# A change to a kernel

A Trainium2 kernel in raw Bass. Each change is traced through the code before it is run; then its result is given, and at the end why.

## The inputs

From the reference program:

~~~python
kernel_name = 'mk_adaln_ffn_d2_seqx_r4_f7fab0'
~~~

The reference program's inputs, by name, type and shape:

~~~text
x: float32 [8, 256, 256]
itok_B_0_2: int32 [8]
itok_B_0_8: int32 [8]
L0_cond_Wi0: float32 [5, 256, 1024]
L0_cond_Wi1: float32 [5, 256, 1024]
L0_cond_Wo: float32 [5, 1024, 256]
L0_cond_sWi0: float32 [256, 1024]
L0_cond_sWi1: float32 [256, 1024]
L0_cond_sWo: float32 [1024, 256]
L0_cond_g0: float32 [512, 256]
L0_cond_g1: float32 [256, 2]
L0_ffn_ln_gamma: float32 [256]
L0_ffn_ln_beta: float32 [256]
L0_ffn_router_w: float32 [8, 256]
L0_ffn_gate_up_w: float32 [8, 1024, 256]
L0_ffn_down_w: float32 [8, 256, 512]
L1_cond_W1: float32 [10, 256, 64]
L1_cond_b1: float32 [10, 64]
L1_cond_W2: float32 [10, 64, 256]
L1_cond_b2: float32 [10, 256]
L1_cond_gamma: float32 [10, 256]
L1_cond_beta: float32 [10, 256]
L1_ffn_w1: float32 [1024, 256]
L1_ffn_b1: float32 [1024]
L1_ffn_w2: float32 [256, 1024]
L1_ffn_b2: float32 [256]
~~~

## The kernel

This version passes the check below. Parts that the changes do not touch are left out, as marked.

~~~python
from contextlib import ExitStack
import numpy as np
import concourse.bass as bass
from concourse import mybir
P = 128
F32, F16, BF16, I32 = mybir.dt.float32, mybir.dt.float16, mybir.dt.bfloat16, mybir.dt.int32
ALU = mybir.AluOpType
ACT = mybir.ActivationFunctionType
AX = mybir.AxisListType.X
SX, SW = 16.0, 1024.0
SH = 256.0
SN, SE, SHE = 8.0, 256.0, 64.0
# ... lines 13 to 20 left out
def linker(eng, sem, base=0):
    n = [0]
    def link(ins, reg=None, met=None):
        n[0] += 1
        ins.then_inc(sem, 1)
        if reg is None:
            eng.wait_ge(sem, base + n[0])
        else:
            hold(eng, reg, sem, base + n[0], met)
    link.n = n
    return link
def build(nc, x, xT, itokA, itokC, Wi0, Wi1, Wo, sWi0, sWi1, sWo, g0, g1T, gamma0, beta0, routerT, guT, dnT,
          cW1, cb1T, cW2, cb2, cgammaT, cbetaT, w1T, b1T, w2T, b2, out):
    NB, S, D = x.shape
    TOK = NB * S
    NT = TOK // P
    TB = S // P
    KD = D // P
    NEA, _, F = Wi0.shape
    FC = F // P
    PAIRS = FC // 2
    NP = 2 * PAIRS
    E, _, F2 = guT.shape
    FE = F2 // 2
    KE = FE // P
    NL, _, A = cW1.shape
    TOPK = 2
    NBLK = (TOPK * TOK + E * (P - 1)) // P
    UNR = 3
# ... lines 50 to 56 left out
    PHASES = [(0, 9, 4), (9, 17, 6), (17, NBLK, NB)]
# ... lines 58 to 64 left out
    with ExitStack() as ctx:
# ... lines 66 to 69 left out
        def sem(name):
            return ctx.enter_context(nc.semaphore(name))
# ... lines 72 to 78 left out
        hid_hl = sb("hid_hl", [P, 2, 2, 2, S], F16)
# ... lines 80 to 99 left out
        itC = sb("itC", [1, NB], I32)
# ... lines 101 to 129 left out
        tab = book[:, 0:4 * NBLK]
        tab_i = tab.bitcast(I32)
        o = 4 * NBLK
        be_i, src_i = (book[0:1, o + n * NBLK:o + (n + 1) * NBLK].bitcast(I32) for n in range(2))
# ... lines 134 to 159 left out
        halves = [pb(f"psum_half{i}", [P, 4, 512]) for i in range(2)]
        pG = [halves[0][:, i, :] for i in range(2)]
        pL = [halves[0][:, 2 + i, :] for i in range(2)]
        pD = halves[1][:, 0:2, :]
        pM, pR = halves[1][:, 2, :], halves[1][:, 3, :]
# ... lines 165 to 177 left out
        up_done, dn_done = sem("up_done"), sem("dn_done")
# ... lines 179 to 248 left out
        def load_entry(sp, i, u):
# ... lines 250 to 253 left out
            sp.dma_start(tab[:, bass.ds(j * 4, 4)], place_dram[bass.ds(row, P), :]).then_inc(tab_in[u], 16)
# ... lines 255 to 265 left out
        def cond_sp(sp):
            sp.dma_start(itA[0:1, :], itokA.rearrange("(a n) -> a n", a=1)).then_inc(ids_in, 16)
            sp.dma_start(itC[0:1, :], itokC.rearrange("(a n) -> a n", a=1)).then_inc(ids_in, 16)
# ... lines 269 to 384 left out
        def norm_root(pool, g, lk):
# ... lines 386 to 389 left out
            nc.gpsimd.tensor_tensor(nmr, zero2, vpe, ALU.subtract).then_inc(rstd_done, 1)
# ... lines 391 to 398 left out
        def place_rows(pool, n):
            pool.wait_ge(pads_stored, 16)
            pool.wait_ge(placed, n + 1)
            nc.gpsimd.tensor_tensor(vals_i[:, :, 2:4], vals_i[:, :, 2:4],
                                    batch_rows[:, 0:1].unsqueeze(2).to_broadcast([P, GA, 2]), ALU.add).then_inc(pool_route, 1)
# ... lines 404 to 408 left out
        def cond_pool(pool, held, gather):
# ... lines 410 to 415 left out
            link(nc.gpsimd.affine_select(out=ident[:, :], in_=ident[:, :], compare_op=ALU.not_equal, fill=1.0,
                                         base=0, pattern=[[-1, P]], channel_multiplier=1))
            upper = xnT[:, 0, 0:P]
            link(nc.gpsimd.affine_select(out=upper, in_=ones[:, :], compare_op=ALU.is_gt, fill=0.0,
                                         base=0, pattern=[[1, P]], channel_multiplier=-1))
# ... lines 421 to 444 left out
            def iteration(i):
# ... lines 446 to 456 left out
                if i == NB - 1:
                    pool.wait_ge(xn_stored, 16 * PHASES[0][2])
                    pool.wait_ge(up_done, (NB - 1) * NP + PAIRS)
# ... lines 460 to 465 left out
        def move_out(act, dst, count):
            act.wait_ge(dn_done, count)
            nc.scalar.activation(dst[:, :, :], pD[:, :, 0:D], ACT.Copy, scale=1.0 / (SH * SW)).then_inc(ev_done, 1)
# ... lines 469 to 479 left out
        def cond_act(act):
            def early(n):
                src, hi, lo, scale = early_piece(n)
                act.wait_ge(early_arrived[n], 32 if EARLY[n][0] == "x" else 16)
                nc.scalar.activation(hi, src, ACT.Copy, scale=scale).then_inc(early_hi, 1)
            def iteration(i):
                first = isinstance(i, int) and i == 0
                for p in range(NP):
# ... lines 488 to 504 left out
                    for u in pieces_of(i)[p]:
                        src, hi, lo, scale, arrived, loads = conv_piece(u, i)
                        act.wait_ge(arrived, loads * 16)
                        if u == 2 and not first:
                            act.wait_ge(up_done, i * NP)
                        if u == 4 and not first:
                            act.wait_ge(dn_done, i * NP)
                        if u == 6 and first:
                            act.wait_ge(early_lo, 10)
                        nc.scalar.activation(hi, src, ACT.Copy, scale=scale).then_inc(conv_hi, 1)
                    act.wait_ge(h_done, n + 1)
                    if not (first and p < 2):
                        act.wait_ge(dn_done, n - 1)
                    nc.scalar.activation(hid_hl[:, q, 0], hid[:, :, :], ACT.Copy).then_inc(hh_done, 1)
# ... lines 519 to 531 left out
        def gate_dve(dve, held, slot, g, lk):
# ... lines 533 to 542 left out
            if slot == 2:
# ... lines 544 to 548 left out
                nc.vector.tensor_scalar(dl2, logit2, mx1, None, ALU.subtract).then_inc(dlt_done, 1)
# ... lines 550 to 565 left out
        def logits_dve(dve, g, lk):
# ... lines 567 to 572 left out
            v.tensor_tensor(lg, lg, m2.unsqueeze(2).to_broadcast([P, TB, E]), ALU.subtract).then_inc(shift_done, 1)
# ... lines 574 to 621 left out
        def table_dve(dve, step, phase, lk):
# ... lines 623 to 625 left out
            late = int(phase > 0)
            cmp, sel = (at[late][:, 0:n * E].rearrange("p (j e) -> p j e", e=E) for at in (cmp_at, sel_at))
            before = sel_at[late][:, 0:(E + 1) * E].rearrange("p (a e) -> p a e", e=E)
            by_j = iota_j[0:1, 0:n].unsqueeze(2).to_broadcast([1, n, E])
            def over_j(ap):
                return ap.unsqueeze(1).to_broadcast([1, n, E])
# ... lines 632 to 635 left out
            if step == "counts":
# ... lines 637 to 640 left out
                if phase:
                    lk(v.tensor_tensor(free_e, nbf_e, used[:, 0:E], ALU.subtract))
                    free = free_e
                lk(v.tensor_tensor(before, ecap[0:1, :].unsqueeze(2).to_broadcast([1, E + 1, E]),
                                   ecap[0:1, 0:E].unsqueeze(1).to_broadcast([1, E + 1, E]), ALU.is_gt))
                lk(v.tensor_tensor(before, before, free.unsqueeze(1).to_broadcast([1, E + 1, E]), ALU.mult))
                lk(v.tensor_reduce(from_e, before, AX, ALU.add))
                if phase:
                    lk(v.tensor_tensor(val_e, used, from_e, ALU.subtract))
# ... lines 650 to 659 left out
            if step == "blocks":
                exp_f = lg_row[:, 0:n]
                lk(v.tensor_tensor(cmp, over_j(from_e[:, 1:E + 1]), by_j, ALU.is_le))
                lk(v.tensor_tensor(step_e, val_e[:, 1:E + 1], val_e[:, 0:E], ALU.subtract))
                lk(v.tensor_tensor(sel, cmp, over_j(step_e), ALU.mult))
                lk(v.tensor_reduce(exp_f, cmp, AX, ALU.add))
                lk(v.tensor_scalar(be_i[:, first:end], exp_f, float(E - 1), None, ALU.min))
# ... lines 667 to 669 left out
        def cond_dve(dve, held, first_split):
            def early(n):
                src, hi, lo, scale = early_piece(n)
                dve.wait_ge(early_hi, n + 1)
                nc.vector.scalar_tensor_tensor(lo, src, scale, hi, ALU.mult, ALU.subtract).then_inc(early_lo, 1)
            for n in range(PRO):
                early(n)
            def iteration(i):
                first = isinstance(i, int) and i == 0
                second = isinstance(i, int) and i == 1
                last = isinstance(i, int) and i == NB - 1
                lk = linker(dve, dve_link, (i - 1) * DVE_LINKS)
                for p in range(NP):
                    n = i * NP + p
# ... lines 684 to 687 left out
                    nc.vector.scalar_tensor_tensor(hid[:, :, :], pL[q][:, :].rearrange("p (c s) -> p c s", c=2),
# ... lines 689 to 692 left out
                    def split():
                        dve.wait_ge(hh_done, n + 1)
                        nc.vector.tensor_tensor(hid_hl[:, q, 1], hid[:, :, :], hid_hl[:, q, 0],
                                                ALU.subtract).then_inc(hl_done, 1)
                    soon = p == PAIRS + 1 or (last and p == NP - 1)
# ... lines 698 to 701 left out
                    for u in pieces_of(i)[p]:
                        src, hi, lo, scale, arrived, loads = conv_piece(u, i)
                        dve.wait_ge(conv_hi, converted(i, u))
                        nc.vector.scalar_tensor_tensor(flat3(lo), src, scale, flat3(hi),
                                                       ALU.mult, ALU.subtract).then_inc(conv_lo, 1)
# ... lines 707 to 716 left out
                    if last and p == NP - 1:
# ... lines 718 to 732 left out
        def gate_pe(pe, held, step, g):
            if step == "columns":
# ... lines 735 to 739 left out
                for c in range(2 * KD):
                    src = (E_out if c < KD else S_out)[0:1, 0, (c % KD) * P:(c % KD + 1) * P]
                    last = nc.tensor.transpose(pR[:, c:c + 1], src, ident[0:1, 0:1])
                last.then_inc(gt_done, 1)
            if step == "hidden":
                pe.wait_ge(gprod_done, g + 1)
                nc.tensor.matmul(pR[:, 0:D], ones[:, :], gprod, start=True, stop=True).then_inc(hg_done, 1)
            if step == "transpose":
                pe.wait_ge(xn_ready, g + 1)
                for t in range(TB):
                    for k in range(KD):
                        last = nc.tensor.transpose(pM[:, k * S + t * P:k * S + (t + 1) * P],
                                                   XN[:, t, k * P:(k + 1) * P], ident[:, :])
                last.then_inc(xnt_done, 1)
            if step == "logits":
                pe.wait_ge(xnTc_done, g + 1)
                for t in range(TB):
                    for k in range(KD):
                        last = nc.tensor.matmul(pM[:, t * E:(t + 1) * E], xnT[:, k, t * P:(t + 1) * P],
# ... lines 759 to 781 left out
        def cond_pe(pe, held, first_rows):
            def up(i, p):
                q, s = p % 2, p // PAIRS
                n = i * NP + p
                if not (isinstance(i, int) and i == 0 and p < 2):
# ... lines 787 to 791 left out
                tok = bass.ds(i * S, S)
                for c in range(2):
                    f = slice((2 * (p % PAIRS) + c) * P, (2 * (p % PAIRS) + c + 1) * P)
                    for bank, j in ((pG[q], 0), (pL[q], 2)):
                        o = bank[:, c * S:(c + 1) * S]
                        wh, wl = ffn_w(s, j), ffn_w(s, j + 1)
                        for k in range(KD):
                            nc.tensor.matmul(o, wh[:, k, f], XTh[:, k, tok], start=(k == 0), stop=False)
                            nc.tensor.matmul(o, wh[:, k, f], XTl[:, k, tok], start=False, stop=False)
                            last = nc.tensor.matmul(o, wl[:, k, f], XTh[:, k, tok], start=False,
                                                    stop=(k == KD - 1))
                last.then_inc(up_done, 1)
            def down(i, p):
                q, s = p % 2, p // PAIRS
                n = i * NP + p
                pe.wait_ge(hl_done, n + 1)
                if p == 0 and not (isinstance(i, int) and i == 0):
                    pe.wait_ge(ev_done, i * 2)
                if p == PAIRS:
                    pe.wait_ge(ev_done, i * 2 + 1)
                    pe.wait_ge(conv_lo, converted(i, 4))
                if p == PAIRS + 2:
                    pe.wait_ge(conv_lo, converted(i, 5))
                woh, wol = ffn_w(s, 4), ffn_w(s, 5)
                for t in range(TB):
                    ts = slice(t * P, (t + 1) * P)
                    for c in range(2):
                        f = 2 * (p % PAIRS) + c
                        hh, hl = hid_hl[:, q, 0, c, ts], hid_hl[:, q, 1, c, ts]
                        nc.tensor.matmul(pD[:, t, 0:D], hh, woh[:, f, :],
                                         start=(p % PAIRS == 0 and c == 0), stop=False)
                        nc.tensor.matmul(pD[:, t, 0:D], hh, wol[:, f, :], start=False, stop=False)
                        last = nc.tensor.matmul(pD[:, t, 0:D], hl, woh[:, f, :], start=False,
                                                stop=(p % PAIRS == PAIRS - 1 and c == 1))
                last.then_inc(dn_done, 1)
            def iteration(i):
                first = isinstance(i, int) and i == 0
                second = isinstance(i, int) and i == 1
                for p in range(NP):
# ... lines 831 to 833 left out
                    if p >= LAG:
                        if first and p - LAG in (0, 2):
                            pe.wait_ge(early_lo, 8 + (p - LAG) // 2)
                        down(i, p - LAG)
                    elif not first:
                        down(i - 1, NP - LAG + p)
# ... lines 840 to 850 left out
            keep_warm(pe, pM, 14)
            pe.wait_ge(early_lo, 1)
            keep_warm(pe, pM, 6)
# ... lines 854 to 859 left out
            down(NB - 1, NP - 2)
            first_rows()
            down(NB - 1, NP - 1)
        mix = ffn_area[:, 0:12 * nw // 2].bitcast(F32)
        xg = [mix[:, u * D:(u + 1) * D] for u in range(UNR)]
        orow = [mix[:, (UNR + u) * D:(UNR + u + 1) * D] for u in range(UNR)]
# ... lines 866 to 873 stand in the diff
                             "hth_done", "htl_done", "dnb_done", "out_ready"))
        mix_link = sem("mix_link")
        NI = NBLK // UNR
        adapt = ffn_area[:, :].bitcast(F32)
        base = 2 * UNR * D + KD * P
        per = KD * A + D + 2 * KD
        aRows = adapt[:, base:base + NB * per].rearrange("p (b v) -> p b v", b=NB)
        aW1 = aRows[:, :, 0:KD * A].rearrange("p b (k a) -> p b k a", k=KD)
        aW2 = aRows[0:A + 1, :, KD * A:KD * A + D]
        aGam = aRows[:, :, KD * A + D:KD * A + D + KD]
        aBet = aRows[:, :, KD * A + D + KD:per]
        base += NB * per
        aB1 = adapt[0:A, base:base + NB]
# ... lines 887 to 892 stand in the diff
        aH = adapt[0:A + 1, base:base + S]
        assert base + S <= 12 * nw // 2, (base + S, 12 * nw // 2)
        X = stage[:, :, :].rearrange("p a b -> p (a b)").rearrange("p (n d) -> p n d", n=NT)
        w1_in = xt_area[:, 0:2 * KD * F].bitcast(F32).rearrange("p (k f) -> p k f", k=KD)
# ... lines 897 to 902 stand in the diff
        one_row = sem("one_row")
        rank_rows = moe_dram[0:TOPK * TOK, :].rearrange("(r b t p) d -> p b r t d", r=TOPK, t=TB, p=P)
        OWN = 2
        rank_in = [[sem(f"rank_in{b}_{r}") for r in range(TOPK)] for b in range(OWN)]
# ... lines 907 to 912 left out
        wq_link, wt_ready, wt_done, wd_ready, wd_done, w_scaled = (sem(n) for n in (
            "wq_link", "wt_ready", "wt_done", "wd_ready", "wd_done", "w_scaled"))
# ... lines 915 to 922 left out
        pW = pM
# ... lines 924 to 926 left out
        def top_of(dve, link, bank, n, top, diag, t_done, d_ready):
            dve.wait_ge(t_done, 1)
            link(nc.vector.tensor_reduce(top, bank[0:n, 0:P], AX, ALU.max))
            nc.vector.tensor_scalar(diag, ident[0:n, 0:n], top, None, ALU.mult).then_inc(d_ready, 1)
        def step_of(dve, link, bank, n, full, step, inv, d_done):
            dve.wait_ge(d_done, 1)
            link(nc.vector.tensor_copy(full, bank[:, P:P + n]))
            link(nc.vector.tensor_scalar(step, full, 1e-6, 1.0 / 127.0, ALU.max, ALU.mult))
            link(nc.vector.reciprocal(inv, step))
        def turn_max(pe, part, bank, n, t_ready, t_done):
            pe.wait_ge(t_ready, 1)
            nc.tensor.transpose(bank[0:n, 0:P], part, ident[:, :]).then_inc(t_done, 1)
        def spread_max(pe, diag, bank, n, d_ready, d_done):
            pe.wait_ge(d_ready, 1)
            nc.tensor.matmul(bank[:, P:P + n], ones[0:n, :], diag, start=True, stop=True).then_inc(d_done, 1)
        SHOWN = -(-PHASES[1][1] // UNR) * UNR
        def moe_pool(pool):
            held = pool.alloc_register("held_pool")
            def gather_shown(j):
# ... lines 946 to 951 left out
                nc.gpsimd.indirect_dma_start(xg[j % UNR], None, xn_dram[0:known, :], bass.IndirectOffsetOnAxis(
                    ap=tab_i[:, 4 * j + 3:4 * j + 4], axis=0)).then_inc(xg_in[j % UNR], 16)
            def scatter_shown(j):
                pool.wait_ge(out_ready, j + 1)
                nc.gpsimd.indirect_dma_start(moe_dram, bass.IndirectOffsetOnAxis(
                    ap=tab_i[:, 4 * j + 2:4 * j + 3], axis=0), orow[j % UNR], None).then_inc(moe_stored[j % UNR], 16)
            def gather(i, u, links):
# ... lines 959 to 961 left out
                nc.gpsimd.tensor_copy(tok_col[:, u:u + 1], tab_i[:, bass.ds(j * 4 + 3, 1)]).then_inc(mix_link, 1)
                hold(pool, held, mix_link, links, (consts, 10))
                nc.gpsimd.indirect_dma_start(xg[u], None, xn_dram, bass.IndirectOffsetOnAxis(
                    ap=tok_col[:, u:u + 1], axis=0)).then_inc(xg_in[u], 16)
            def scatter(i, u, links):
                j = i * UNR + u
                pool.wait_ge(moe_stored[u], i * 16)
                nc.gpsimd.tensor_copy(dest_col[:, u:u + 1], tab_i[:, bass.ds(j * 4 + 2, 1)]).then_inc(mix_link, 1)
                pool.wait_ge(mix_link, links)
                hold(pool, held, out_ready, j + 1, (consts, 10))
                nc.gpsimd.indirect_dma_start(moe_dram, bass.IndirectOffsetOnAxis(
                    ap=dest_col[:, u:u + 1], axis=0), orow[u], None).then_inc(moe_stored[u], 16)
# ... lines 974 to 977 left out
            for j in range(SHOWN):
                if j + UNR + 1 < SHOWN + UNR:
# ... lines 980 to 996 left out
                if j == 10:
                    place_rows(pool, 3)
                    scatter_places(range(0, 4))
                if j == 11:
# ... lines 1001 to 1014 stand in the diff
            def split_x(j):
                act.wait_ge(xt_done, j + 1)
                nc.scalar.activation(xgT[:, 0], pX[:, 0:D].rearrange("p (k s) -> p k s", k=KD), ACT.Copy,
                                     scale=SN).then_inc(xh_done, 1)
            def emit(j):
                act.wait_ge(dnb_done, j + 1)
                if j >= UNR:
# ... lines 1022 to 1028 stand in the diff
                if not last:
                    split_x(j + 1)
                if isinstance(j, int) and 0 < j < SHOWN:
                    emit(j - 1)
                if isinstance(j, int) and j == 2:
# ... lines 1034 to 1055 stand in the diff
            for n, part in enumerate(w2q):
                nc.scalar.activation(part, w2_in[:, n * 4:(n + 1) * 4, :], ACT.Copy, bias=-MAGIC)
        def moe_sp(sp):
            store_xn = cond_sp(sp)
# ... lines 1060 to 1062 left out
            for k in range(KD):
                sp.dma_start(w1_in[:, k, :], w1T.rearrange("(k p) f -> p k f", p=P)[:, k]).then_inc(ffn1_in, 16)
            for c in range(0, FC, FC // 2):
                sp.dma_start(w2_in[:, c:c + FC // 2], w2T.rearrange("(c p) d -> p c d", p=P)[:, c:c + FC // 2]
# ... lines 1067 to 1088 stand in the diff
                sp.wait_ge(moe_stored[u], NI * 16)
            for b in range(RB):
                load_rows(sp, b)
        def moe_dve(dve):
            def split_x(j):
                dve.wait_ge(xh_done, j + 1)
                nc.vector.scalar_tensor_tensor(xgT[:, 1], pX[:, 0:D].rearrange("p (k s) -> p k s", k=KD), SN,
                                               xgT[:, 0], ALU.mult, ALU.subtract).then_inc(xl_done, 1)
            def emit(i, u):
                dve.wait_ge(dnb_done, i * UNR + u + 1)
                if not (isinstance(i, int) and i == 0):
                    dve.wait_ge(moe_stored[u], i * 16)
                nc.vector.tensor_scalar(orow[u], pD[:, 0, 0:D], 1.0 / (SHE * SE), None,
# ... lines 1102 to 1120 stand in the diff
            route_dve(dve, "probs", 2, rl)
            route_dve(dve, "first", 2, rl)
            gl = linker(dve, dve_link, (NB - 1) * DVE_LINKS)
            def finish_rows():
                dve.wait_ge(rstd_done, NB)
                dve.wait_ge(res_done, NB)
                for t in range(TB):
                    rl(nc.vector.tensor_scalar(XN[:, t, :], XN[:, t, :], mv[:, t, 0:1], rstd[:, t:t + 1],
                                               ALU.subtract, ALU.mult))
                gb = gam[:, :].unsqueeze(1).to_broadcast([P, TB, D])
                bb = bet[:, :].unsqueeze(1).to_broadcast([P, TB, D])
# ... lines 1132 to 1137 left out
            def between(j):
# ... lines 1139 to 1166 left out
                    table_dve(dve, "read", 2, tl)
                if j == 11:
                    table_dve(dve, "counts", 2, tl)
                if j == 12:
# ... lines 1171 to 1177 stand in the diff
            halves_of_w = [w1_in[:, k, :] for k in range(KD)] + [
                w2_in[:, c:c + FC // 2, :].rearrange("p c d -> p (c d)") for c in range(0, FC, FC // 2)]
            def weight_max(n):
                lk(nc.vector.tensor_reduce(wpart[:, n:n + 1], halves_of_w[n], AX, ALU.max, apply_absolute_value=True))
            for u in range(UNR):
                block(NI - 3, u)
# ... lines 1184 to 1186 left out
            block(NI - 2, 0)
            weight_max(3)
            block(NI - 2, 1)
            nc.vector.tensor_reduce(wmax, wpart.rearrange("p (w h) -> p w h", h=2), AX, ALU.max).then_inc(wt_ready, 1)
            block(NI - 2, 2)
            top_of(dve, lk, pW, 2, wtop, wdiag, wt_done, wd_ready)
            block(NI - 1, 0)
            step_of(dve, lk, pW, 2, wall, wstep, winv, wd_done)
            for j, w in enumerate((w1_in, w2_in)):
                nc.vector.tensor_scalar(w, w, winv[:, j:j + 1], MAGIC, ALU.mult, ALU.add).then_inc(w_scaled, 1)
                block(NI - 1, j + 1, last=(j == 1))
            emit(NI - 1, UNR - 1)
# ... lines 1199 to 1201 left out
        def moe_pe(pe):
            def transpose_x(i, u):
                pe.wait_ge(xg_in[u], i * 16 + 16)
                if not (isinstance(i, int) and i * UNR + u == 0):
                    pe.wait_ge(xl_done, i * UNR + u)
                for k in range(KD):
                    last = nc.tensor.transpose(pX[:, k * P:(k + 1) * P], xg[u][:, k * P:(k + 1) * P], ident[:, :])
                last.then_inc(xt_done, 1)
            def gate_up(i, u):
                j = i * UNR + u
# ... lines 1212 to 1219 stand in the diff
                        nc.tensor.matmul(bank[:, :], xgT[:, 0, k, :], wh, start=(k == 0), stop=False)
                        nc.tensor.matmul(bank[:, :], xgT[:, 1, k, :], wh, start=False, stop=False)
                        last = nc.tensor.matmul(bank[:, :], xgT[:, 0, k, :], wl, start=False, stop=(k == KD - 1))
                    last.then_inc(gu_done, 1)
            def transpose_h(j):
                pe.wait_ge(hm_done, j + 1)
                if not (isinstance(j, int) and j == 0):
                    pe.wait_ge(htl_done, j)
                for k in range(KE):
                    last = nc.tensor.transpose(pH[:, k * P:(k + 1) * P], hm[:, k * P:(k + 1) * P], ident[:, :])
                last.then_inc(ht_done, 1)
# ... lines 1231 to 1258 stand in the diff
                pe.wait_ge(gelu_done, NB * NP)
                transpose_x(0, 0)
            cond_pe(pe, held, first_rows)
            pe.wait_ge(table_ready, 1)
            pe.reg_load(expert[0], be_i[0:1, 0:1])
            pe.wait_ge(h_done, NB * NP)
            pe.wait_ge(conv_lo, NB * NCONV)
            for j in range(SHOWN):
                if j + 1 in (PHASES[1][0], PHASES[2][0]):
                    pe.wait_ge(table_ready, 2 if j + 1 == PHASES[1][0] else 3)
# ... lines 1269 to 1275 stand in the diff
                block(NI - 2, u)
            turn_max(pe, wmax, pW, 2, wt_ready, wt_done)
            block(NI - 1, 0)
            spread_max(pe, wdiag, pW, 2, wd_ready, wd_done)
            for u in range(1, UNR):
                block(NI - 1, u, last=(u == UNR - 1))
            down(NI - 1, UNR - 1)
            keep_warm(pe, pR, 38)
# ... lines 1284 to 1296 left out
        pT2, pA, pT3 = pR, pG[1], [pG[0], pL[0]]
# ... lines 1298 to 1315 left out
        def adapt_act(act):
            for step in range(-1, NB + 3):
                b = step
                if 0 <= b < NB:
# ... lines 1320 to 1322 left out
                    nc.scalar.activation(aH[0:A, :], pA[0:A, 0:S], ACT.Relu, bias=aB1[:, b:b + 1]).then_inc(relu_done, 1)
                b = step + 1
                if b < NB:
# ... lines 1326 to 1328 left out
                    nc.scalar.activation(x2T, pT2.rearrange("p (k s) -> p k s", k=KD), ACT.Copy).then_inc(t2c_done, 1)
# ... lines 1330 to 1337 left out
                if 0 <= b < NB:
                    act.wait_ge(t3_done, b + 1)
                    for k in range(KD):
                        last = nc.scalar.activation(x3T[:, k, b * S:(b + 1) * S], pT3[b % 2][:, k * S:(k + 1) * S],
                                                    ACT.Identity, bias=aBet[:, b, k:k + 1], scale=aGam[:, b, k:k + 1])
# ... lines 1343 to 1345 left out
        def adapt_dve(dve):
            v = nc.vector
            st = stats[:, :].rearrange("p (n s) -> p n s", s=6)
            for step in range(-1, NB + 4):
# ... lines 1350 to 1374 left out
                if 0 <= b < NB:
# ... lines 1376 to 1381 left out
                    else:
                        for n in range(b * TB, (b + 1) * TB):
                            v.tensor_scalar(X3[:, n, :], X3[:, n, :], mvv[:, n, 0:1], rstd_all[:, n:n + 1],
                                            ALU.subtract, ALU.mult).then_inc(nrm2_dve, 1)
# ... lines 1386 to 1396 left out
        def adapt_pe(pe):
            pe.wait_ge(one_row, 1)
            for step in range(-1, NB + 3):
                b = step
                if b == 0:
                    keep_warm(pe, pL[1], 2)
                if 0 <= b < NB:
# ... lines 1404 to 1406 left out
                    for k in range(KD):
                        last = nc.tensor.matmul(pA[0:A, 0:S], aW1[:, b, k, :], x2T[:, k, :],
# ... lines 1409 to 1421 left out
                if 0 <= b < NB:
                    if b >= NB - 3:
                        keep_warm(pe, pL[1], 2)
# ... lines 1425 to 1435 left out
                if step == NB + 2:
                    keep_warm(pe, pL[1], 4)
                b = step
                if 0 <= b < NB:
# ... lines 1440 to 1442 left out
                    for t in range(TB):
                        last = nc.tensor.matmul(pD[:, t, 0:D], aH[:, t * P:(t + 1) * P], aW2[:, b, :],
# ... lines 1445 to 1448 left out
        HT = TOK // 2
# ... lines 1450 to 1469 left out
        acc = [halves[t // 8][:, (t % 8) // 2, (t % 2) * D:(t % 2 + 1) * D] for t in range(NT)]
        def gelu_ready(f, hi):
            return sum(b - a for g, a, b in GELU[:[n for n, p in enumerate(GELU) if p[0] == f and p[2] == hi][0] + 1])
# ... lines 1473 to 1481 left out
        def bias_parts(pool):
# ... lines 1483 to 1485 left out
            for n in range(3):
                lk(nc.gpsimd.tensor_copy(b2_parts[n], left))
                if n < 2:
                    lk(nc.gpsimd.tensor_tensor(b2_left, left, b2_parts[n], ALU.subtract))
                    left = b2_left
            nc.gpsimd.memset(b2_left[:, 0:1], 0.0).then_inc(b2_done, 1)
        def ffn1_pool(pool):
            for n, b in enumerate(BY_POOL):
# ... lines 1494 to 1496 left out
        def ffn1_act(act):
            nc.scalar.activation(tiny[:, 52:53], iota_p[:, :], ACT.Gelu)
            act.wait_ge(r1_done, 1)
            nc.scalar.activation(x3q[:, :, 0:CH], x3T[:, :, 0:CH], ACT.Copy, bias=-MAGIC).then_inc(q1_act, 1)
            act.wait_ge(s1_done, 1)
            for n, (f, a, b) in enumerate(GELU):
                if n == 1:
                    act.wait_ge(r1_done, 3)
                    nc.scalar.activation(x3q[:, :, 2 * CH:3 * CH], x3T[:, :, 2 * CH:3 * CH], ACT.Copy,
                                         bias=-MAGIC).then_inc(q1_act, 1)
                act.wait_ge(mm1_done, MM1.index((f, (b - 1) // 2)) + 1)
                nc.scalar.activation(h_all[:, f, a * CH:b * CH],
                                     halves[f % 2][:, a:b, :].rearrange("p b n -> p (b n)"),
                                     ACT.Gelu, bias=b1s[:, f:f + 1], scale=s1).then_inc(g_done, b - a)
            for u in ON_ACT:
# ... lines 1512 to 1515 left out
                for b in SCALED_AT.get(u, ()):
                    act.wait_ge(s2_done, 1)
                    act.wait_ge(acc_done, b + 1)
                    bank = halves[b // 4][:, b % 4, :].rearrange("p (t d) -> p t d", t=TB)
                    nc.scalar.activation(X3[:, b * TB:(b + 1) * TB, :], bank, ACT.Copy, scale=s2).then_inc(sc_done, 1)
# ... lines 1521 to 1524 left out
        def ffn1_dve(dve):
# ... lines 1526 to 1534 left out
            def back_x(c):
                dve.wait_ge(r1_done, c + 1)
                v.tensor_scalar(x3q[:, :, c * CH:(c + 1) * CH], x3T[:, :, c * CH:(c + 1) * CH], MAGIC, None,
                                ALU.subtract).then_inc(q1_dve, 1)
# ... lines 1539 to 1554 left out
            def grid_h(u):
                f, c = UNITS[u]
                part = h_all[:, f, c * HT:(c + 1) * HT]
                v.tensor_scalar(part, part, hinv, MAGIC, ALU.mult, ALU.add).then_inc(rh_done, 1)
            def back_h(u):
                f, c = UNITS[u]
                dve.wait_ge(rh_done, u + 1)
                v.tensor_scalar(hq[:, f, c * HT:(c + 1) * HT], h_all[:, f, c * HT:(c + 1) * HT], MAGIC, None,
                                ALU.subtract).then_inc(qh_dve, 1)
# ... lines 1564 to 1570 left out
            for b in BY_DVE:
                dve.wait_ge(acc_done, b + 1)
                bank = halves[b // 4][:, b % 4, :].rearrange("p (t d) -> p t d", t=TB)
                v.scalar_tensor_tensor(X3[:, b * TB:(b + 1) * TB, :], bank, s2, X[:, b * TB:(b + 1) * TB, :],
                                       ALU.mult, ALU.add).then_inc(o_done, 1)
        def max_everywhere(pe, part, bank, rdy, dn):
            pe.wait_ge(rdy, 1)
            nc.tensor.matmul(bank[:, 0:P], part.to_broadcast([P, P]), ident[:, :], start=True, stop=True).then_inc(dn, 1)
# ... lines 1579 to 1686 left out
~~~

## The check

Each version is built for the chip and then run in the instruction-level simulator with its race detector on. The run must end, and the outputs must be finite and agree with the reference within bounds. A version can fail by a data race, a semaphore race, a deadlock, NaN or inf, wrong values, a read of memory that it has not written, or a refusal by the build. The simulator fills memory that was never written with NaN and refuses most reads of bytes that still belong to an earlier tile.

## Change 1, to the kernel above

~~~diff
--- before.py
+++ after.py
@@ -866,8 +866,20 @@
         sg = gelu_g[:, :, :].rearrange("p c s -> p (c s)")
         hm = hid[:, :, :].rearrange("p c s -> p (c s)")
         xgT = mix[:, 2 * UNR * D:2 * UNR * D + KD * P].bitcast(F16).rearrange("p (h k s) -> p h k s", h=2, k=KD)
-        hT = hid_hl[:, 0].rearrange("p h c s -> p h (c s)").rearrange("p h (k s) -> p h k s", k=KE)
+        hT_near = hid_hl[:, 0].rearrange("p h c s -> p h (c s)").rearrange("p h (k s) -> p h k s", k=KE)
         pX, pH = pG[1], pL[1]
+        TURNED = range(NBLK - UNR * 5, NBLK - 2)
+        up_banks = [pL[0], halves[1][:, 1, :], pM]
+        turned_in = [sem(f"turned_in{u}") for u in range(UNR)]
+        X_LOOP = TURNED.start // UNR
+        def is_turned(j):
+            return not isinstance(j, int) or j in TURNED
+        def up_bank(j, u):
+            return up_banks[u] if is_turned(j) else pL[0]
+        def out_of(j):
+            if not isinstance(j, int) or j - 2 in TURNED:
+                return 2 if not isinstance(j, int) or j - 1 in TURNED else 2
+            return None if j - 1 in TURNED else 1
         xg_in, moe_stored = [sem(f"xg_in{u}") for u in range(UNR)], [sem(f"moe_stored{u}") for u in range(UNR)]
         xt_done, xh_done, xl_done, gu_done, silu_done, hm_done, ht_done, hth_done, htl_done, dnb_done, out_ready = (
             sem(n) for n in ("xt_done", "xh_done", "xl_done", "gu_done", "silu_done", "hm_done", "ht_done",
@@ -887,6 +899,7 @@
         base += NB
         RB = 4
         rr = adapt[:, base:base + RB * TOPK * TB * D].rearrange("p (q r t d) -> p q r t d", q=RB, r=TOPK, t=TB)
+        h_at = [adapt[:, base + n * KE * P:base + (n + 1) * KE * P].bitcast(F16) for n in range(2 * UNR)]
         base += RB * TOPK * TB * D
         x2T = adapt[:, base:base + KD * S].rearrange("p (k s) -> p k s", k=KD)
         base += KD * S
@@ -897,6 +910,10 @@
         w2_in = xt_area[:, 2 * KD * F:].bitcast(F32).rearrange("p (c d) -> p c d", c=FC)
         b1_sb = tiny[:, 44:44 + FC]
         b2_sb = gam[:, :]
+        h_split = [h_at[u].rearrange("p (h f) -> p h f", h=2) for u in range(UNR)]
+        h_turned = [h_at[UNR + u].rearrange("p (h k s) -> p h k s", h=2, k=KE) for u in range(UNR)]
+        def hT_of(j, u):
+            return h_turned[u] if is_turned(j) else hT_near
         adapt_in, ffn1_in = sem("adapt_in"), sem("ffn1_in")
         FFN1_LOADS = 16 * (KD + 2 + 2 + NB)
         rows_in = [sem(f"rows_in{q}") for q in range(RB)]
@@ -1001,14 +1018,14 @@
                     scatter_places(range(4, GA))
                 if j:
                     scatter_shown(j - 1)
-            scatter_shown(SHOWN - 1)
             I0 = SHOWN // UNR
             with pool.Fori(I0, NI - 1) as i:
                 for u in range(UNR):
                     gather(i + 1, u, (i - I0) * 2 * UNR + 2 * u + 1)
-                    scatter(i, u, (i - I0) * 2 * UNR + 2 * u + 2)
-            for u in range(UNR):
-                scatter(NI - 1, u, (NI - 1 - I0) * 2 * UNR + u + 1)
+                    scatter(i if u else i - 1, (u - 1) % UNR, (i - I0) * 2 * UNR + 2 * u + 2)
+            for n in range(UNR + 1):
+                j = (NI - 1) * UNR + n - 1
+                scatter(j // UNR, j % UNR, (NI - 1 - I0) * 2 * UNR + n + 1)
             nc.gpsimd.memset(aH[A:A + 1, :], 1.0).then_inc(one_row, 1)
             pool.wait_ge(one_row, 1)
         def moe_act(act):
@@ -1022,7 +1039,7 @@
                     act.wait_ge(moe_stored[j % UNR], j // UNR * 16)
                 nc.scalar.activation(orow[j % UNR], pD[:, 0, 0:D], ACT.Copy,
                                      scale=1.0 / (SHE * SE)).then_inc(out_ready, 1)
-            def block(j, last=False):
+            def block(j, u, last=False):
                 act.wait_ge(gu_done, 2 * j + 1)
                 nc.scalar.activation(sg, pG[0][:, :], ACT.Silu,
                                      scale=tab[:, bass.ds(j * 4, 1)]).then_inc(silu_done, 1)
@@ -1034,22 +1051,28 @@
                     turned_out(act, NB - 2)
                 if isinstance(j, int) and j == 6:
                     turned_out(act, NB - 1)
-                act.wait_ge(ht_done, j + 1)
-                nc.scalar.activation(hT[:, 0], pH[:, :].rearrange("p (k s) -> p k s", k=KE),
-                                     ACT.Copy).then_inc(hth_done, 1)
+                if is_turned(j):
+                    if not isinstance(j, int) or j - UNR in TURNED:
+                        act.wait_ge(dnb_done, j - UNR + 1)
+                    act.wait_ge(hm_done, j + 1)
+                    nc.scalar.activation(h_split[u][:, 0], hm, ACT.Copy).then_inc(hth_done, 1)
+                else:
+                    act.wait_ge(ht_done, j + 1 if j < TURNED.start else j + 1 - len(TURNED))
+                    nc.scalar.activation(hT_near[:, 0], pH[:, :].rearrange("p (k s) -> p k s", k=KE),
+                                         ACT.Copy).then_inc(hth_done, 1)
             cond_act(act)
             split_x(0)
             act.wait_ge(y_done, NB - 1)
             move_out(act, E_out, NB * NP)
             nc.scalar.activation(tiny[:, 52:53], ones[:, 0:1], ACT.Silu)
             normalise(act, NB - 2)
-            for j in range(SHOWN):
-                block(j)
-            with act.Fori(SHOWN // UNR, NI - 1) as i:
+            for j in range((X_LOOP + 1) * UNR):
+                block(j, j % UNR)
+            with act.Fori(X_LOOP + 1, NI - 1) as i:
                 for u in range(UNR):
-                    block(i * UNR + u)
+                    block(i * UNR + u, u)
             for u in range(UNR):
-                block((NI - 1) * UNR + u, last=(u == UNR - 1))
+                block((NI - 1) * UNR + u, u, last=(u == UNR - 1))
             act.wait_ge(w_scaled, 1)
             nc.scalar.activation(w1q, w1_in, ACT.Copy, bias=-MAGIC)
             act.wait_ge(w_scaled, 2)
@@ -1067,22 +1090,32 @@
                              ).then_inc(ffn1_in, 16)
             sp.dma_start(b1_sb, b1T).then_inc(ffn1_in, 16)
             sp.dma_start(b2_sb, b2.partition_broadcast(P)).then_inc(ffn1_in, 16)
+            def adapter(b, part=None):
+                n = sp.value_load(itC[0:1, bass.ds(b, 1)], min_val=0, max_val=NL - 1)
+                one = bass.ds(n, 1)
+                at = bass.ds(b, 1)
+                if part != 1:
+                    sp.dma_start(aW1[:, at], cW1[one, :, :].rearrange("l (k p) a -> p l k a", p=P)).then_inc(adapt_in, 16)
+                    sp.dma_start(aW2[0:A, at, :], cW2[one, :, :].rearrange("l a d -> a l d")).then_inc(adapt_in, 16)
+                    sp.dma_start(aW2[A:A + 1, at, :], cb2[one, :].unsqueeze(0)).then_inc(adapt_in, 16)
+                if part != 0:
+                    sp.dma_start(aB1[:, at], cb1T[one, :, :].rearrange("l a o -> (l a) o")).then_inc(adapt_in, 16)
+                    sp.dma_start(aGam[:, at, :], cgammaT[one, :, :].rearrange("l p k -> p l k")).then_inc(adapt_in, 16)
+                    sp.dma_start(aBet[:, at, :], cbetaT[one, :, :].rearrange("l p k -> p l k")).then_inc(adapt_in, 16)
+            sp.wait_ge(dn_done, NB * NP)
+            with sp.Fori(0, NB // 2) as b:
+                adapter(b)
             load_table(sp, 2)
             sp.wait_ge(res_stored, 16 * NB)
             for b in range(NB):
                 t = slice(b * TB, (b + 1) * TB)
                 sp.dma_start(X[:, t, :], res_dram.rearrange("(n p) d -> p n d", p=P)[:, t]).then_inc(ffn1_in, 16)
-            sp.wait_ge(dn_done, NB * NP)
-            with sp.Fori(0, NB) as b:
-                n = sp.value_load(itC[0:1, bass.ds(b, 1)], min_val=0, max_val=NL - 1)
-                one = bass.ds(n, 1)
-                at = bass.ds(b, 1)
-                sp.dma_start(aW1[:, at], cW1[one, :, :].rearrange("l (k p) a -> p l k a", p=P)).then_inc(adapt_in, 16)
-                sp.dma_start(aW2[0:A, at, :], cW2[one, :, :].rearrange("l a d -> a l d")).then_inc(adapt_in, 16)
-                sp.dma_start(aW2[A:A + 1, at, :], cb2[one, :].unsqueeze(0)).then_inc(adapt_in, 16)
-                sp.dma_start(aB1[:, at], cb1T[one, :, :].rearrange("l a o -> (l a) o")).then_inc(adapt_in, 16)
-                sp.dma_start(aGam[:, at, :], cgammaT[one, :, :].rearrange("l p k -> p l k")).then_inc(adapt_in, 16)
-                sp.dma_start(aBet[:, at, :], cbetaT[one, :, :].rearrange("l p k -> p l k")).then_inc(adapt_in, 16)
+            for n, j in enumerate(TURNED):
+                u = j % UNR
+                sp.wait_ge(htl_done, j + 1)
+                sp.dma_start_transpose(h_turned[u].rearrange("p h k s -> p (h k) s"), h_at[u]).then_inc(turned_in[u], 16)
+                if n < NB:
+                    adapter(NB // 2 + n // 2, n % 2)
             sp.wait_ge(adapt_in, 6 * 16 * NB)
             sp.wait_ge(ffn1_in, FFN1_LOADS)
             for u in range(UNR):
@@ -1102,19 +1135,27 @@
                                         ALU.mult).then_inc(out_ready, 1)
             def block(i, u, first=False, last=False, between=None):
                 j = i * UNR + u
+                if not isinstance(j, int) or j - 1 in TURNED:
+                    dve.wait_ge(htl_done, j)
                 dve.wait_ge(silu_done, j + 1)
                 dve.wait_ge(gu_done, 2 * j + 2)
-                nc.vector.scalar_tensor_tensor(hm, pL[0][:, :], tab[:, bass.ds(j * 4 + 1, 1)], sg,
+                nc.vector.scalar_tensor_tensor(hm, up_bank(j, u), tab[:, bass.ds(j * 4 + 1, 1)], sg,
                                                ALU.mult, ALU.mult).then_inc(hm_done, 1)
                 if not last:
                     split_x(j + 1)
-                if not first and not between:
-                    emit(i if u else i - 1, (u - 1) % UNR)
+                back = out_of(j)
+                if not first and not between and back:
+                    emit(i if u >= back else i - 1, (u - back) % UNR)
+                if last:
+                    emit(i, u - 1)
                 if between:
                     between(j)
                 dve.wait_ge(hth_done, j + 1)
-                nc.vector.tensor_tensor(hT[:, 1], pH[:, :].rearrange("p (k s) -> p k s", k=KE), hT[:, 0],
-                                        ALU.subtract).then_inc(htl_done, 1)
+                if is_turned(j):
+                    nc.vector.tensor_tensor(h_split[u][:, 1], hm, h_split[u][:, 0], ALU.subtract).then_inc(htl_done, 1)
+                else:
+                    nc.vector.tensor_tensor(hT_near[:, 1], pH[:, :].rearrange("p (k s) -> p k s", k=KE), hT_near[:, 0],
+                                            ALU.subtract).then_inc(htl_done, 1)
             held = dve.alloc_register("held_dve")
             tl, rl = cond_dve(dve, held, lambda: split_x(0))
             g = NB - 1
@@ -1171,7 +1212,9 @@
                     table_dve(dve, "blocks", 2, tl)
             for j in range(SHOWN):
                 block(j // UNR, j % UNR, first=(j == 0), between=between)
-            with dve.Fori(SHOWN // UNR, NI - 3) as i:
+            for j in range(SHOWN, (X_LOOP + 1) * UNR):
+                block(j // UNR, j % UNR)
+            with dve.Fori(X_LOOP + 1, NI - 3) as i:
                 for u in range(UNR):
                     block(i, u)
             lk = linker(dve, wq_link)
@@ -1212,8 +1255,8 @@
                 e = pe.snap(expert[u], min_val=0, max_val=E - 1)
                 pe.wait_ge(xl_done, j + 1)
                 if not (isinstance(j, int) and j == 0):
-                    pe.wait_ge(hm_done, j)
-                for h, bank in enumerate((pG[0], pL[0])):
+                    pe.wait_ge(silu_done if is_turned(j) and (not isinstance(j, int) or j - 1 in TURNED) else hm_done, j)
+                for h, bank in enumerate((pG[0], up_bank(j, u))):
                     for k in range(KD):
                         wh = GUh[:, k, bass.ds(e, 1), h * FE:(h + 1) * FE].rearrange("p e f -> p (e f)")
                         wl = GUl[:, k, bass.ds(e, 1), h * FE:(h + 1) * FE].rearrange("p e f -> p (e f)")
@@ -1231,28 +1274,41 @@
             def down(i, u):
                 j = i * UNR + u
                 e = pe.snap(expert[u % UNR], min_val=0, max_val=E - 1)
-                pe.wait_ge(htl_done, j + 1)
+                if is_turned(j):
+                    pe.wait_ge(turned_in[u], (i - X_LOOP) * 16 + 16)
+                else:
+                    pe.wait_ge(htl_done, j + 1)
                 if not (isinstance(j, int) and j == 0):
                     pe.wait_ge(out_ready, j)
                 for k in range(KE):
                     wh = DNh[:, k, bass.ds(e, 1), :].rearrange("p e d -> p (e d)")
                     wl = DNl[:, k, bass.ds(e, 1), :].rearrange("p e d -> p (e d)")
                     o = pD[:, 0, 0:D]
-                    nc.tensor.matmul(o, hT[:, 0, k, :], wh, start=(k == 0), stop=False)
-                    nc.tensor.matmul(o, hT[:, 1, k, :], wh, start=False, stop=False)
-                    last = nc.tensor.matmul(o, hT[:, 0, k, :], wl, start=False, stop=(k == KE - 1))
+                    nc.tensor.matmul(o, hT_of(j, u)[:, 0, k, :], wh, start=(k == 0), stop=False)
+                    nc.tensor.matmul(o, hT_of(j, u)[:, 1, k, :], wh, start=False, stop=False)
+                    last = nc.tensor.matmul(o, hT_of(j, u)[:, 0, k, :], wl, start=False, stop=(k == KE - 1))
                 last.then_inc(dnb_done, 1)
             def block(i, u, first=False, last=False, between=()):
                 j = i * UNR + u
                 gate_up(i, u)
                 for step, b in between:
                     gate_pe(pe, held, step, b)
+                late = out_of(j) != 1
+                def next_expert():
+                    pe.reg_load(expert[(u + 1) % UNR], be_i[0:1, bass.ds(j + 1, 1)])
                 if not last:
-                    pe.reg_load(expert[(u + 1) % UNR], be_i[0:1, bass.ds(j + 1, 1)])
+                    if not late:
+                        next_expert()
                     transpose_x(i + 1 if u == UNR - 1 else i, (u + 1) % UNR)
-                if not first:
+                back = out_of(j)
+                if not first and back:
+                    down(i if u >= back else i - 1, (u - back) % UNR)
+                if not last and late:
+                    next_expert()
+                if last:
                     down(i, u - 1)
-                transpose_h(j)
+                if not is_turned(j):
+                    transpose_h(j)
             held = pe.alloc_register("held_pe")
             expert = [pe.alloc_register(f"expert{u}") for u in range(UNR)]
             def first_rows():
@@ -1269,7 +1325,9 @@
                 if j == 1:
                     pe.wait_ge(ev_done, 2 * NB)
                 block(j // UNR, j % UNR, first=(j == 0), between=STEPS_IN.get(j, []))
-            with pe.Fori(SHOWN // UNR, NI - 2) as i:
+            for j in range(SHOWN, (X_LOOP + 1) * UNR):
+                block(j // UNR, j % UNR)
+            with pe.Fori(X_LOOP + 1, NI - 2) as i:
                 for u in range(UNR):
                     block(i, u)
             for u in range(UNR):
~~~

### Trace

1. The hunks, in order.
   - Names: `hT` becomes `hT_near`. `TURNED`, `up_banks` (pL[0], halves[1] bank 1, pM), three `turned_in` semaphores, `X_LOOP` and `out_of` are new.
   - `h_at`: six FP16 buffers laid over `rr` in `adapt`. `h_split` is the first three and `h_turned` the last three.
   - Pool: scatters lag one block more, on `out_ready` and `moe_stored`.
   - Act: for turned blocks it copies `hm` to `h_split[u][:, 0]` without a PE transpose. Loop bounds change.
   - SP: adapter loads are split, and a DMA transpose per turned block increments `turned_in[u]`.
   - DVE: a wait on `htl_done`, the up bank by `up_bank(j, u)`, the lag of `emit`, the low half into `h_split[u][:, 1]`, loop bounds.
   - PE: the wait in `gate_up`, the up bank, `down` lagging two blocks, the expert load moved, `transpose_h` dropped for turned blocks, loop bounds.

2. Numbers. `acc` spreads NT tiles over `halves[t // 8]`, two per bank, which suggests NT=16, NB=8, S=256, D=256. Taking E=8, NBLK=(4096+1016)//128=39 and NI=13. Then `TURNED` = 24..36, `X_LOOP`=8, SHOWN=18. Block (i,u) is j=3i+u. Symbolically, `TURNED` ends at NBLK-3, so block (NI-2, 2) = NBLK-4 is always turned, whatever E is, provided NBLK = 3·NI.

3. Buffers. With KE=4, each `h_at` is 512 fp32 columns, so six take 3072. `rr` is 4·2·2·256 = 4096, so they fit. `load_rows` comes after `sp.wait_ge(moe_stored[u], NI * 16)`, hence after every `down`. No overlap in time with `rr`.

4. Does the `h_at[u]` reuse race with the DMA transpose? Act at j=27 waits `dnb_done` 25, the completion of down(24), which waited `turned_in[0]` 16. The transpose that read `h_at[0]` is therefore complete. SP overwrites `h_turned[0]` only after `htl_done` 28, which follows act's write and so the same wait. Closed. For j=36, `(12 - 8) * 16 + 16` = 80, matching transposes 24, 27, 30, 33 and 36. Each semaphore has one transpose in flight.

5. Is the transpose operand legal? It is FP16, 128 partitions, SBUF destination, issued from SP. The Trainium skill's DMA page asks for 2-byte data, HWDGE and a partition count that is a multiple of 16; all hold. All printed transposes are on the SP stream.

6. The expert registers. In a lagged block, down(j-2) uses `expert[(u - 2) % 3]`, the same register as `expert[(u + 1) % 3]`. `late` puts `next_expert()` after that `down`. At j=24 `out_of` is 1: `expert[1]` is loaded while down(23) uses `expert[2]`. At j=25 it is None and no `down` runs. At j=38 the order is down(36), down(37), and down(38) follows. Each block is consumed once.

7. Transposes by PE resume at 37. Act waits `ht_done` 37+1-13=25. Blocks 0..23 gave 24 and transpose_h(37) gives the 25th. Block 38 waits 26. Counts agree.

8. Pool. I0=6, so the first trip, u=0, scatters (5,2) = block 17 with `moe_stored[2]` ≥ 80, the scatters of 2, 5, 8, 11, 14. The tail runs 35, 36, 37, 38. Link counts stay 2 per pair and then 1 each. Gather j+3 precedes scatter j-1, whose `emit` runs in block j+1 and needs only the x of block j+2. No cycle here.

9. SP. b 0..3 load in the Fori; b 4..7 load as two halves for n=0..7. Total 8·6·16, equal to the later wait. `dn_done` reaches NB·NP within cond_pe, so the earlier wait before `load_table(sp, 2)` does not block on later PE work.

10. The weaker wait in `gate_up`: `silu_done` j instead of `hm_done` j. pG[0] is read by the Silu, covered. The up bank of j was last read at j-3. `xl_done` j+1 comes from split_x(j) in DVE block j-1, behind hm of j-1. Ordinary reuse of the three banks closes. At j=37, `hm_done` 37 covers pL[0], read at 36.

11. Who else uses the new up banks? halves[1] bank 1 is pD's second bank; `down` here uses only `pD[:, 0, 0:D]`. pM has another user: `pW = pM`. PE calls `turn_max(pe, wmax, pW, 2, wt_ready, wt_done)` right after blocks (NI-2, u), and block (NI-2, 2), j=35, now has `up_banks[2]` = pM. Does anything hold the transpose into pM until DVE has read block 35's up product?

12. The DVE order is `block(NI - 2, 1)` (j=34), then `nc.vector.tensor_reduce(wmax, ...).then_inc(wt_ready, 1)`, then `block(NI - 2, 2)` (j=35). In block 35 DVE waits `silu_done` 36 and `gu_done` 72, then reads `up_bank(35, 2)` = pM[:, 0:512] into `hm`. So `wt_ready` reaches 1 before that read.

13. The PE order in block 35:
   - gate_up(35) writes pM and increments `gu_done` to 72.
   - transpose_x(36) waits `xl_done` 36, which split_x(35) in DVE block 34 gives.
   - down(33) waits `turned_in[0]` (11-8)·16+16=64, behind `htl_done` 34 only, and `out_ready` 33, given by emit(32) in DVE block 34.
   - `next_expert()` follows.
   - transpose_h(35) is skipped by `if not is_turned(j)`, and with it goes its `pe.wait_ge(hm_done, j + 1)` = 36.
   - `turn_max` waits `wt_ready` 1, then `nc.tensor.transpose(bank[0:n, 0:P], ...)` writes pM[0:2, 0:128].

   None of these waits follows DVE's read for block 35. Before the change the up product was in pL[0], and transpose_h(35) also put PE behind `hm_done` 36.

14. Could indirect order come through act? Act's waits for block 35 do not gate PE before `turn_max`; the Silu of 35 feeds DVE. The first PE wait that implies hm of 35 is `xl_done` 37 in gate_up(36), after `turn_max`. The pair is unordered: a PE write and a DVE read of the same bank, quadrant and bytes. The Trainium skill's PSUM page says such concurrent access is a collision and must be semaphore-guarded. Lines 924 to 926 are left out, but `pW = pM` is printed and unchanged.

15. The later pM uses: spread_max follows gate_up(36), which is behind hm of 35, so it adds nothing. Registers for the unrolled `value_load` calls cannot be counted from the printed lines.

16. Weighing: buffers, semaphore counts, lag and experts all close. The one fault is pM, shared by block 35's up product and the weight-maximum transpose. If the transpose came first, it would also spoil two rows of the up product, but the missing order exists on every schedule and the race detector is on. The forecast is a data race on PSUM at `turn_max`.

Verdict before the run: it fails with a data race (chance of passing: 5 in 100).

### Result

The version failed with a data race.

~~~text
PsumBankConflict: PSUM bank conflict (core 0): DVE READ(psum_half1) and the earlier PE WRITE(psum_half1) both use PSUM bank 6, partitions 0-31, and nothing orders them: the earlier instruction is PE instruction #3462 and engine DVE is only synchronized with PE instructions through #3447.
Prior Instruction I-11579 :  PE Matmult wait:S[wt_ready]>=1 out=[dt.float32@psum_half1_set+1024:[[2048, 2], [1, 128]]] in=[dt.float32@ident_set:[[128, 128], [1, 128]], dt.float32@spread_set:[[64, 128], [1, 2]]] start_tensor_calc=True stop_tensor_calc=True is_transpose=True tile_size=(128, 32) tile_position=(0, 0)  update:S[wt_done]++1
Current Instruction I-4061 : DVE TensorScalarPtr wait:S[gu_done]>=72 out=[dt.float32@hid_set:[[512, 128], [1, 512]]] in=[dt.float32@psum_half1_set+1024:[[2048, 128], [1, 512]], dt.float32@book_set+141:[[490, 128], [1, 1]], dt.float32@gelu_g_set:[[512, 128], [1, 512]]] op0=AluOpType.mult reverse0=False op1=AluOpType.mult reverse1=False apply_transpose=False is_tensor_scalar_addr=False is_scalar_tensor_tensor=True is_tensor_tensor_scan=False negate_second_output=False  update:S[hm_done]++1
~~~

## Trying a fix

Steps 11 to 14 found this: the PE transpose waiting `wt_ready` writes `psum_half1` at offset 1024, which is `pM`, and the DVE read waiting `gu_done` 72 is block 35's product. `turn_max` needs `hm_done` at 36, lost with `transpose_h(35)`.

~~~diff
--- before.py
+++ after.py
@@ -1333,4 +1333,5 @@
             for u in range(UNR):
                 block(NI - 2, u)
+            pe.wait_ge(hm_done, (NI - 1) * UNR)
             turn_max(pe, wmax, pW, 2, wt_ready, wt_done)
             block(NI - 1, 0)
~~~

Blocks 0 to 35 give `hm_done` 36, so the transpose follows the last product read from `pM`; blocks 36 to 38 use `pL[0]`. No deadlock: DVE reaches that read with `silu_done` 36 and `gu_done` 72, both fed by matmuls that PE has already issued, and `htl_done` 35, which needs nothing later from PE. `spread_max` stays behind `wd_ready`. The remaining risk is a second fault after this point, in the adapter phase or in left-out lines. Chance of passing: 84 in 100.

The patched version passed the check.

The run confirms that the one wait orders the PE transpose behind the read, with no deadlock and no second fault under this check; the patched version was not run on a chip. The patch cures the fault and keeps the whole change. It gives up only the chance for `turn_max` to run before DVE has read block 35's product: `gate_up(36)` already waits `xl_done` 37, which follows that read. The printed lines show another place to mend: DVE's `tensor_reduce` into `wmax`, moved behind `block(NI - 2, 2)`, would raise `wt_ready` only after that read. That version was not run.

## Why change 1 failed

The rule comes from the message and the Trainium skill's PSUM page: accesses by two engines to one bank and quadrant must be ordered. Before the change the up product lay in `pL[0]`, which `turn_max` never writes, and `transpose_h(35)` also kept PE behind its read.

By that page the fault is real for a chip too: if the two accesses overlap in time, they raise PSUM_COLLISION and can return wrong data.

The trace in hindsight. Steps 11 to 14 decided it, and they hold. Step 10 says that the up bank of block j was last read at j-3. That is true of blocks 27 to 36 but false of 25 and 26: blocks 22 and 23 used `pL[0]`, and the last readers of their two new banks came before the turned blocks. Part of that order rests on left-out lines, and the patched run showed no fault in it. Recounted: 2·35+2 = 72, NI = 13, (NI−1)·UNR = 36, `ht_done` 38−13 = 25, `turned_in[0]` 64 for block 33 and 80 for block 36. Step 2 inferred its sizes from the printed `acc` line and took E=8; the 72 in the message confirms that the block is 35. Step 15 left open the registers for the unrolled `value_load` calls; the patched version, which keeps them, settles that for the build and simulator. It likewise supports, in the simulator, the closures of steps 3 to 10 on buffers, lags and counts.

To carry over. When a change moves a matmul output into another PSUM bank or drops a step with its wait, list every alias of the bank (here `pW = pM`). For each access there, find what orders it against the accesses of other engines to the same quadrant; here that was a wait to put PE's later write behind the last read of the moved output.
